# A change to a kernel

A Trainium2 kernel in Tile. Each change is traced through the code before it is run; then its result is given, and at the end why.

## The inputs

From the reference program:

~~~python
kernel_name = 'mk_gnn_preln_d2_gnn_r8_4c0f3e'
~~~

The reference program's inputs, by name, type and shape:

~~~text
x: float32 [12500, 160]
src: int32 [212500]
dst: int32 [212500]
edge_attr_16: float32 [212500, 16]
edge_attr_3: float32 [212500, 3]
edge_attr_4: float32 [212500, 4]
edge_attr_64: float32 [212500, 64]
node_vec1: float32 [12500, 1]
L0_gnn_Wfc1: float32 [16, 64]
L0_gnn_Wfc2: float32 [64, 192]
L0_gnn_Wsc0: float32 [64, 64]
L0_gnn_Wsc1: float32 [32, 32]
L0_gnn_Wl1_0: float32 [64, 64]
L0_gnn_Wl1_1: float32 [32, 32]
L0_gnn_Wl2_s: float32 [96, 64]
L0_gnn_Wl2_v: float32 [96, 32]
L0_gnn_Wa: float32 [96, 1]
L1_gnn_W_skip0: float32 [64, 96]
L1_gnn_W_skip1: float32 [32, 32]
L1_gnn_W_nl0: float32 [64, 64]
L1_gnn_W_nl1: float32 [32, 32]
L1_gnn_W_fc1: float32 [64, 64]
L1_gnn_W_fc2: float32 [64, 224]
L1_gnn_W_out_s: float32 [96, 96]
L1_gnn_W_out_v: float32 [128, 32]
~~~

## The kernel

This version passes the check below.

~~~python
import math
from contextlib import ExitStack
import concourse.bass as bass
import concourse.tile as tile
from concourse import mybir
from concourse.masks import make_identity
from concourse._compat import with_exitstack
F32 = mybir.dt.float32
BF16 = mybir.dt.bfloat16
I32 = mybir.dt.int32
AF = mybir.ActivationFunctionType
ALU = mybir.AluOpType
AX = mybir.AxisListType
PSUM = bass.MemoryType.PSUM
DRAM = bass.MemoryType.DRAM
P = 128
N = 12500
D = 160
S0, V1 = 64, 32
NB = 98
NP = P * NB
CB = 7
NCB = NB // CB
E = 212500
T = 1668
EP = T * P
PAD = N + 12
S = 3
NG = T // S
W = 32
HB = 160
HC = HB + 1
NQ = NG // 2
CQ = 2
G = 4
NQ1 = T // G
CT = 12
NCH = T // CT
CE = CT * P
CW = CT // S
K = 4
TR = NP
NT = NP + P
C0 = 385
C1 = 480
GV = 9
@with_exitstack
def gnn_kernel(ctx: ExitStack, tc: tile.TileContext, a, out):
    nc = tc.nc
    tt = nc.vector.tensor_tensor
    dram = ctx.enter_context(tc.tile_pool(name="dram", bufs=1, space=DRAM))
    const = ctx.enter_context(tc.tile_pool(name="const", bufs=1))
    fast = ctx.enter_context(ExitStack())
    res = fast.enter_context(tc.tile_pool(name="res", bufs=1))
    xr = res.tile([P, NB, D], F32, name="xr")
    xin = a["x"].rearrange("(p b) d -> p b d", b=NB)
    for c in range(NCB):
        nc.sync.dma_start(xr[:, c * CB:(c + 1) * CB, :], xin[:, c * CB:(c + 1) * CB, :])
    na = res.tile([P, NB], F32, name="na")
    nc.sync.dma_start(na, a["node_vec1"].rearrange("(p b) o -> p (b o)", b=NB))
    idx = {"src": res.tile([P, T], I32, name="idx_src")}
    nc.sync.dma_start(idx["src"], a["src_col"])
    where = res.tile([P, T], I32, name="where")
    fi = res.tile([P, NG], I32, name="fi")
    nc.sync.dma_start(fi, a["dst_ends"][0:1, :].to_broadcast([P, NG]))
    nw = res.tile([P, NCH], I32, name="nw")
    for k in range(CW):
        nc.sync.dma_start(nw[k * W:(k + 1) * W, :], a["win_first"][k:k + 1, :].to_broadcast([W, NCH]))
    ident = const.tile([P, P], F32, name="ident")
    make_identity(nc, ident)
    jp = const.tile([P, P], I32, name="jp")
    nc.gpsimd.iota(jp, pattern=[[1, P]], base=0, channel_multiplier=-1)
    before = const.tile([P, P], F32, name="before")
    nc.vector.tensor_scalar(before, jp, 0.0, None, op0=ALU.is_lt)
    tri = const.tile([P, 1], I32, name="tri")
    nc.gpsimd.iota(tri, pattern=[[1, 1]], base=TR, channel_multiplier=1)
    trash = const.tile([P, 1], F32, name="trash")
    nc.vector.tensor_copy(trash, tri)
    zero = const.tile([P, 4 * HC], F32, name="zero")
    nc.vector.memset(zero, 0.0)
    one = const.tile([P, 1], F32, name="one")
    nc.vector.memset(one, 1.0)
    oneb = const.tile([P, 1], BF16, name="oneb")
    nc.vector.memset(oneb, 1.0)
    wi = const.tile([P, W], I32, name="wi")
    nc.gpsimd.iota(wi, pattern=[[1, W]], base=0, channel_multiplier=0)
    inw = const.tile([P, W], F32, name="inw")
    nc.vector.tensor_copy(inw, wi)
    nf = res.tile([P, NCH], F32, name="nf")
    with tc.tile_pool(name="pm", bufs=1) as wk:
        pm = wk.tile([P, 1], I32, name="pm")
        nc.gpsimd.iota(pm, pattern=[[1, 1]], base=0, channel_multiplier=1)
        nc.vector.tensor_scalar(pm, pm, W - 1, None, op0=ALU.bitwise_and)
        tt(nf, nw, pm.to_broadcast([P, NCH]), ALU.add)
    def load(shape, src, name):
        t = const.tile(shape, F32, name=name)
        nc.scalar.dma_start(t, src)
        return t
    def scaled(t, s):
        nc.vector.tensor_scalar(t, t, s, None, op0=ALU.mult)
        return t
    w0_1 = const.tile([32, P], F32, name="w0_1")
    nc.vector.memset(w0_1, 0.0)
    w0_2 = const.tile([P, 192], F32, name="w0_2")
    for i in range(2):
        nc.scalar.dma_start(w0_1[i * 16:(i + 1) * 16, i * 64:(i + 1) * 64], a["L0_gnn_Wfc1"])
        for to, of, n in ((0, 64, 64), (64, 160, 32), (96, 0, 64), (160, 128, 32)):
            nc.scalar.dma_start(w0_2[i * 64:(i + 1) * 64, to:to + n], a["L0_gnn_Wfc2"][:, of:of + n])
    scaled(w0_1, 1.0 / 4.0)
    scaled(w0_2, 1.0 / 8.0)
    n0_s = const.tile([64, 2, 64], F32, name="n0_s")
    n0_v = const.tile([96, 2, 96], F32, name="n0_v")
    nc.vector.memset(n0_v, 0.0)
    for i, (s, v) in enumerate((("L0_gnn_Wl1_0", "L0_gnn_Wl1_1"), ("L0_gnn_Wsc0", "L0_gnn_Wsc1"))):
        nc.scalar.dma_start(n0_s[:, i, :], a[s])
        for m in range(3):
            nc.scalar.dma_start(n0_v[m * V1:(m + 1) * V1, i, m * V1:(m + 1) * V1], a[v])
    scaled(n0_s, 1.0 / 8.0)
    scaled(n0_v, 1.0 / math.sqrt(V1))
    o0_s = const.tile([96, 65], F32, name="o0_s")
    nc.scalar.dma_start(o0_s[:, 0:64], a["L0_gnn_Wl2_s"])
    nc.scalar.dma_start(o0_s[:, 64:65], a["L0_gnn_Wa"])
    scaled(o0_s[64:96], 1.0 / math.sqrt(3.0))
    o0_v = load([96, 32], a["L0_gnn_Wl2_v"], "o0_v")
    w1_1 = const.tile([P, P], F32, name="w1_1")
    nc.vector.memset(w1_1, 0.0)
    w1_2 = const.tile([P, 224], F32, name="w1_2")
    for i in range(2):
        nc.scalar.dma_start(w1_1[i * 64:(i + 1) * 64, i * 64:(i + 1) * 64], a["L1_gnn_W_fc1"])
        for to, of, n in ((0, 64, 64), (64, 0, 64), (128, 128, 32), (160, 192, 32), (192, 160, 32)):
            nc.scalar.dma_start(w1_2[i * 64:(i + 1) * 64, to:to + n], a["L1_gnn_W_fc2"][:, of:of + n])
    n1_s = const.tile([64, 160], F32, name="n1_s")
    nc.scalar.dma_start(n1_s[:, 0:64], a["L1_gnn_W_nl0"])
    nc.scalar.dma_start(n1_s[:, 64:160], a["L1_gnn_W_skip0"])
    n1_v = const.tile([96, 2, 96], F32, name="n1_v")
    nc.vector.memset(n1_v, 0.0)
    for i, v in enumerate(("L1_gnn_W_nl1", "L1_gnn_W_skip1")):
        for m in range(3):
            nc.scalar.dma_start(n1_v[m * V1:(m + 1) * V1, i, m * V1:(m + 1) * V1], a[v])
    o1_s = scaled(load([96, 96], a["L1_gnn_W_out_s"], "o1_s"), 1.0 / 32.0)
    o1_v = load([128, 32], a["L1_gnn_W_out_v"], "o1_v")
    scaled(o1_v[0:64], math.sqrt(3.0) / 32.0)
    scaled(o1_v[64:96], 1.0 / 32.0)
    scaled(o1_v[96:128], math.sqrt(1.5) / 32.0)
    ft0 = dram.tile([NP, D], F32, name="ft0")
    ft1 = dram.tile([NP, D], F32, name="ft1")
    sums = [dram.tile([NT, 4 * HC], F32, name=f"sums_{k}") for k in range(2)]
    acc1 = [dram.tile([NT, C1], F32, name=f"acc1_{k}") for k in range(K)]
    skip = dram.tile([NP, 192], F32, name="skip")
    def clear(t, cols, b0=0, n=NT // P):
        nc.sync.dma_start(t.rearrange("(p b) c -> p b c", p=P)[:, b0:b0 + n, :],
                          zero[:, None, :cols].to_broadcast([P, n, cols]))
    for k in range(2):
        clear(sums[k], 4 * HC)
    def blocks(t, c):
        return t[0:NP, :].rearrange("(p b) c -> p b c", b=NB)[:, c * CB:(c + 1) * CB, :]
    def stepped(v, i, by):
        ap = [list(x) for x in v.ap]
        ap[i][0] = by
        return bass.AP(tensor=v.tensor, offset=v.offset, ap=ap)
    def planes(v):
        return v.rearrange("p b (u m) -> p b m u", m=3)
    def split(v):
        return v.rearrange("p b (m u) -> p b m u", m=3)
    def normed(wk, xs, nb):
        mean = wk.tile([P, nb], F32, name="mean")
        nc.vector.tensor_reduce(mean, xs, AX.X, ALU.add)
        nc.vector.tensor_scalar(mean, mean, -1.0 / D, None, op0=ALU.mult)
        xc = wk.tile([P, nb, D], F32, name="xc", bufs=1)
        tt(xc[:, :, :S0], xs[:, :, :S0], mean[:, :, None].to_broadcast([P, nb, S0]), ALU.add)
        tt(split(xc[:, :, S0:]), planes(xs[:, :, S0:]),
           mean[:, :, None, None].to_broadcast([P, nb, 3, V1]), ALU.add)
        h = wk.tile([P, nb, D], F32, name="h")
        nc.scalar.activation(h, xc, AF.Square)
        var = wk.tile([P, nb], F32, name="var")
        nc.vector.tensor_reduce(var, h, AX.X, ALU.add)
        nc.vector.tensor_scalar(var, var, 1.0 / D, 1e-5, op0=ALU.mult, op1=ALU.add)
        nc.scalar.activation(var, var, AF.Sqrt)
        nc.vector.reciprocal(var, var)
        nc.vector.scalar_tensor_tensor(h, xc, 0.0, var[:, :, None].to_broadcast([P, nb, D]),
                                       op0=ALU.max, op1=ALU.mult)
        return h
    def node_chunk(wk, ps, xs, cb, emit):
        h = normed(wk, xs, cb)
        for b0 in range(0, cb, 4):
            nb = min(4, cb - b0)
            t0 = ps.tile([S0, 4, P], F32, name="t0", bufs=1)
            t1 = ps.tile([96, 4, P], F32, name="t1", bufs=1)
            for j in range(nb):
                nc.tensor.transpose(t0[:, j, :], h[:, b0 + j, :S0], ident)
                nc.tensor.transpose(t1[:, j, :], h[:, b0 + j, S0:], ident)
            h0 = wk.tile([S0, 4, P], F32, name="h0")
            h1 = wk.tile([96, 4, P], F32, name="h1")
            nc.vector.tensor_copy(h0[:, :nb], t0[:, :nb])
            nc.scalar.copy(h1[:, :nb], t1[:, :nb])
            for j in range(nb):
                emit(b0 + j, h0[:, j, :], h1[:, j, :])
    def first_maps(ps, h0, h1, f, x, an):
        nd = ps.tile([P, 2, D], F32, name="nd")
        nc.tensor.matmul(nd[:, :, :S0], h0, n0_s, start=True, stop=True)
        nc.tensor.matmul(nd[:, :, S0:], h1, n0_v, start=True, stop=True)
        nc.scalar.activation(f, nd[:, 0, :], AF.Copy, scale=an)
        x0, x1 = x[:, :S0], x[:, S0:].rearrange("p (u m) -> p u m", m=3)
        nc.vector.scalar_tensor_tensor(x0, nd[:, 1, :S0], an, x0, op0=ALU.mult, op1=ALU.add)
        nc.vector.scalar_tensor_tensor(
            x1, nd[:, 1, S0:].rearrange("p (m u) -> p u m", m=3), an, x1, op0=ALU.mult, op1=ALU.add)
    def second_maps(ps, h0, h1, f, sk):
        nd = ps.tile([P, 352], F32, name="nd")
        nc.tensor.matmul(nd[:, 0:64], h0, n1_s[:, 0:64], start=True, stop=True)
        nc.tensor.matmul(nd[:, 256:352], h0, n1_s[:, 64:160], start=True, stop=True)
        nc.tensor.matmul(nd[:, 64:256], h1, n1_v.rearrange("k i n -> k (i n)"), start=True, stop=True)
        nc.scalar.copy(f[:, 0:160], nd[:, 0:160])
        nc.scalar.copy(sk, nd[:, 160:352])
    with tc.tile_pool(name="nwk0", bufs=2) as wk, tc.tile_pool(name="nps0", bufs=2, space=PSUM) as ps:
        for c in range(NCB):
            f = wk.tile([P, CB, D], F32, name="f")
            def emit(b, h0, h1):
                n = c * CB + b
                first_maps(ps, h0, h1, f[:, b, :], xr[:, n, :], na[:, n:n + 1])
            node_chunk(wk, ps, xr[:, c * CB:(c + 1) * CB, :], CB, emit)
            nc.scalar.dma_start(blocks(ft0, c), f)
    def first_of(to, nd, node):
        nc.vector.tensor_scalar(nd, nd, 0.0, None, op0=ALU.is_equal)
        less = nd
        nc.vector.scalar_tensor_tensor(less, node, trash, nd, op0=ALU.subtract, op1=ALU.mult)
        nc.vector.tensor_scalar(to, less, trash, None, op0=ALU.add)
    def products(pr, wp, g, n):
        w = wp[:, 0:n].rearrange("p t (k u) -> p t k u", k=2)
        o = pr.rearrange("p t (k u) -> p t k u", k=2)
        tt(o[:, :, :, 0:S0], w[:, :, :, 0:S0], g[:, :, None, :S0].to_broadcast([P, n, 2, S0]), ALU.mult)
        tt(o[:, :, :, S0:].rearrange("p t k (m u) -> p t k m u", m=3),
           w[:, :, :, None, S0:96].to_broadcast([P, n, 2, 3, V1]),
           split(g[:, :, S0:])[:, :, None].to_broadcast([P, n, 2, 3, V1]), ALU.mult)
    def weights0(wp, hs, a_, n, keep):
        for j in range(n):
            keep(nc.tensor.matmul(wp[:, j].rearrange("p (k u) -> p k u", k=2)[:, :, 0:96],
                                  hs[a_ * 64:(a_ + 1) * 64, j * P:(j + 1) * P], w0_2[a_ * 64:(a_ + 1) * 64],
                                  start=True, stop=True))
    def keep(i):
        tc.keep_in_program_order(i)
    hidden = {"write": None}
    def row(gr, most):
        traced = nc.cur_bb.bb.instructions
        n = len(traced)
        v = nc.sync.value_load(fi[0:1, gr:gr + 1], min_val=0, max_val=most)
        if hidden["write"] is not None:
            for i in traced[n:]:
                if "TensorLoad" in type(i).__name__:
                    tc.add_manual_dep(i, hidden["write"].ins.name, mybir.DependencyInfo(
                        mybir.DependencyClass.NoSync, mybir.DependencyReason.DATA), reason="order")
        return v
    with ExitStack() as st:
        ep = st.enter_context(tc.tile_pool(name="ep0", bufs=1))
        ld = st.enter_context(tc.tile_pool(name="ld0", bufs=2))
        gp = st.enter_context(tc.tile_pool(name="gp0", bufs=6))
        wk = st.enter_context(tc.tile_pool(name="wk0", bufs=4))
        ps = st.enter_context(tc.tile_pool(name="ps0", bufs=1, space=PSUM))
        sh = ep.tile([P, T, 4], F32, name="sh")
        nc.sync.dma_start(sh, a["ea4"])
        dst = ep.tile([P, T], I32, name="dst")
        nc.sync.dma_start(dst, a["dst_col"])
        srcf = ep.tile([P, T], F32, name="srcf")
        nc.vector.tensor_copy(srcf, idx["src"])
        at = ep.tile([P, NG, S], F32, name="at")
        tt(at, dst.rearrange("p (g s) -> p g s", s=S),
           fi[:, :, None].to_broadcast([P, NG, S]), ALU.subtract)
        atf = at.rearrange("p g s -> p (g s)")
        def summed(gr, hit, fac, pr):
            ag = ps.tile([P, 2 * HB + 1], F32, name="ag", bufs=2)
            for j in range(S):
                keep(nc.tensor.matmul(ag[0:W, 2 * HB:], hit[:, j], oneb, start=j == 0, stop=j == S - 1))
            for j in range(S):
                keep(nc.tensor.matmul(ag[:, 0:2 * HB], fac[:, j].rearrange("p m w -> p (m w)"), pr[:, j, :],
                                      start=j == 0, stop=j == S - 1))
            so = wk.tile([P, HC], F32, name="so", bufs=4)
            nc.scalar.copy(so, ag[:, 0:HC])
            nc.scalar.copy(so[0:W], ag[0:W, HB:])
            n0 = row(gr, NP - W)
            hidden["write"] = nc.sync.dma_start(
                sums[gr % 2][bass.ds(n0, W), :].rearrange("n (m c) -> m n c", m=4), so)
        def hide(q):
            if q >= NQ:
                return
            if q % CQ == 0:
                hidden["ft"] = ld.tile([32, CQ * S * P], F32, name="ft")
                nc.sync.dma_start(hidden["ft"], a["ea16"][:, q * S * P:(q + CQ) * S * P])
            hp = ps.tile([P, S * P], F32, name="hp", bufs=2)
            keep(nc.tensor.matmul(hp, w0_1, hidden["ft"][:, q % CQ * S * P:(q % CQ + 1) * S * P],
                                  start=True, stop=True))
            hidden[q] = wk.tile([P, S * P], F32, name="hs")
            nc.scalar.activation(hidden[q], hp, AF.Silu)
        hide(0)
        last = None
        for gr in range(NG):
            q, a_ = divmod(gr, 2)
            t0 = gr * S
            g = gp.tile([P, S, D], F32, name="g")
            for j in range(S):
                nc.gpsimd.indirect_dma_start(
                    out=g[:, j, :], out_offset=None, in_=ft0[:, :],
                    in_offset=bass.IndirectOffsetOnAxis(ap=idx["src"][:, t0 + j:t0 + j + 1], axis=0))
            hit = wk.tile([P, S, W], BF16, name="hit")
            tt(hit, inw[:, None, :].to_broadcast([P, S, W]),
               atf[:, t0:t0 + S, None].to_broadcast([P, S, W]), ALU.is_equal)
            fac = wk.tile([P, S, 4, W], F32, name="fac")
            tt(fac, hit[:, :, None, :].to_broadcast([P, S, 4, W]),
               sh[:, t0:t0 + S, :, None].to_broadcast([P, S, 4, W]), ALU.mult)
            wp = ps.tile([P, S, 256], F32, name="wp", bufs=2)
            weights0(wp, hidden[q], a_, S, keep)
            if a_:
                hide(q + 1)
            if last:
                summed(*last)
            if gr % CW == 0:
                hidden["rows"] = ld.tile([P, CE], I32, name="rows")
                nc.sync.dma_start(hidden["rows"], a["src_row"][:, t0 * P:t0 * P + CE].to_broadcast([P, CE]))
                hidden["nd"] = wk.tile([P, CT], F32, name="nd", bufs=2)
            for j in range(S):
                u = gr % CW * S + j
                seen = wk.tile([P, P], F32, name="seen", bufs=2)
                nc.vector.scalar_tensor_tensor(seen, hidden["rows"][:, u * P:(u + 1) * P], srcf[:, t0 + j:t0 + j + 1],
                                               before, op0=ALU.is_equal, op1=ALU.mult,
                                               accum_out=hidden["nd"][:, u:u + 1])
            k, b0 = divmod(gr // CW * 3, NT // P)
            if gr % CW == 1 and k < K:
                clear(acc1[k], C1, b0, 3)
            if gr % CW == CW - 1:
                first_of(where[:, t0 + S - CT:t0 + S], hidden["nd"], srcf[:, t0 + S - CT:t0 + S])
            pr = wk.tile([P, S, 2 * HB], F32, name="pr")
            products(pr, wp, g, S)
            last = gr, hit, fac, pr
        summed(*last)
    def mapped(wk, ps, s, nv, wv, ws, v0=0):
        s0 = 0 if v0 else 3 * nv
        tp = ps.tile([P, 4, P], F32, name="tp")
        for m in range(3):
            nc.tensor.transpose(tp[:nv, m, :], s[:, v0 + m * nv:v0 + (m + 1) * nv], ident)
        nc.tensor.transpose(tp[:96, 3, :], s[:, s0:s0 + 96], ident)
        st = wk.tile([P, 4, P], F32, name="st")
        nc.scalar.copy(st[:nv, 0:3], tp[:nv, 0:3])
        nc.vector.tensor_copy(st[:96, 3], tp[:96, 3])
        n = 96 + ws.shape[1]
        y = ps.tile([P, n], F32, name="y")
        for m in range(3):
            nc.tensor.matmul(y[:, m * V1:(m + 1) * V1], st[:nv, m, :], wv, start=True, stop=True)
        nc.tensor.matmul(y[:, 96:n], st[:96, 3, :], ws, start=True, stop=True)
        return y
    def first_factor(al, cnt, nav):
        nc.vector.tensor_scalar(al, cnt, 1.0, None, op0=ALU.max)
        nc.vector.reciprocal(al, al)
        tt(al, al, nav, ALU.mult)
        tt(al, al, al, ALU.mult)
    def first_out(wk, y, al, x):
        by = wk.tile([P, 1], F32, name="by")
        nc.vector.tensor_scalar(by, y[:, 160:161], al, 1.0 / 96.0, op0=ALU.mult, op1=ALU.mult)
        x0, x1 = x[:, :S0], x[:, S0:].rearrange("p (u m) -> p u m", m=3)
        nc.vector.scalar_tensor_tensor(x0, y[:, 96:160], by, x0, op0=ALU.mult, op1=ALU.add)
        nc.vector.scalar_tensor_tensor(
            x1, y[:, 0:96].rearrange("p (m u) -> p u m", m=3), by, x1, op0=ALU.mult, op1=ALU.add)
    ok = const.tile([1, 1], I32, name="ok")
    with tc.tile_pool(name="okw", bufs=1) as wk, tc.tile_pool(name="okp", bufs=1, space=PSUM) as ps:
        bad = wk.tile([P, 1], F32, name="bad")
        e0 = wk.tile([P, T], I32, name="e0")
        e1 = wk.tile([P, T], I32, name="e1")
        nc.sync.dma_start(e0, a["dst_row"].rearrange("o (p t) -> (o p) t", p=P))
        nc.sync.dma_start(e1, a["dst_next"].rearrange("o (p t) -> (o p) t", p=P))
        fall = wk.tile([P, T], F32, name="fall")
        tt(fall, e1, e0, ALU.is_lt)
        nc.vector.tensor_reduce(bad, fall, AX.X, ALU.add)
        ends = wk.tile([1, 2, NG], I32, name="ends")
        nc.sync.dma_start(ends, a["dst_ends"].rearrange("(o k) g -> o k g", o=1))
        d = wk.tile([1, 2, NG], F32, name="d")
        tt(d[:, 0], ends[:, 1], ends[:, 0], ALU.subtract)
        nc.vector.tensor_scalar(d[:, 0], d[:, 0], W - 0.5, None, op0=ALU.is_gt)
        nc.vector.memset(d[:, 1], 0.0)
        tt(d[:, 1, 0:NG - 2], ends[:, 0, 2:NG], ends[:, 0, 0:NG - 2], ALU.subtract)
        nc.vector.tensor_scalar(d[:, 1, 0:NG - 4], d[:, 1, 0:NG - 4], W - 0.5, None, op0=ALU.is_lt)
        real = wk.tile([1, 2], F32, name="real")
        nc.vector.tensor_scalar(real, ends[:, 0, NG - 2:NG], N - 0.5, None, op0=ALU.is_lt)
        nc.vector.tensor_scalar(d[:, 1, NG - 4:NG - 2], d[:, 1, NG - 4:NG - 2], W - 0.5, None, op0=ALU.is_lt)
        tt(d[:, 1, NG - 4:NG - 2], d[:, 1, NG - 4:NG - 2], real, ALU.mult)
        over = wk.tile([1, 1], F32, name="over")
        nc.vector.tensor_reduce(over, d.rearrange("o k g -> o (k g)"), AX.X, ALU.add)
        tot = ps.tile([1, 1], F32, name="tot")
        nc.tensor.matmul(tot, bad, one, start=True, stop=True)
        tt(over, over, tot, ALU.add)
        nc.vector.tensor_copy(ok, over)
    with tc.tile_pool(name="nwk1", bufs=2) as wk, tc.tile_pool(name="nps1", bufs=2, space=PSUM) as ps:
        for c in range(NCB):
            rows = []
            for k in range(2):
                t = wk.tile([P, CB, 4 * HC], F32, name="rows", bufs=3)
                nc.sync.dma_start(t, blocks(sums[k], c))
                rows.append(t.rearrange("p b (m c) -> p b m c", m=4))
            s = wk.tile([P, CB, C0 - 1], F32, name="s")
            vec = split(s[:, :, 0:288])
            tt(vec[:, :, :, 0:S0], rows[0][:, :, 1:4, 0:S0], rows[1][:, :, 1:4, 0:S0], ALU.add)
            tt(vec[:, :, :, S0:96], split(rows[0][:, :, 0, S0:HB]), split(rows[1][:, :, 0, S0:HB]), ALU.add)
            tt(s[:, :, 288:352], rows[0][:, :, 0, 0:S0], rows[1][:, :, 0, 0:S0], ALU.add)
            dots = [rows[k][:, :, 1 + m, S0 + m * V1:S0 + (m + 1) * V1] for m in range(3) for k in range(2)]
            n1 = s[:, :, 352:384]
            tt(n1, dots[0], dots[1], ALU.add)
            for d in dots[2:]:
                tt(n1, n1, d, ALU.add)
            al = wk.tile([P, CB], F32, name="al")
            tt(al, rows[0][:, :, 0, HB], rows[1][:, :, 0, HB], ALU.add)
            first_factor(al, al, na[:, c * CB:(c + 1) * CB])
            for b in range(CB):
                y = mapped(wk, ps, s[:, b, :], 96, o0_v, o0_s)
                n = c * CB + b
                first_out(wk, y, al[:, b:b + 1], xr[:, n, :])
            f = wk.tile([P, CB, D], F32, name="f")
            sk = wk.tile([P, CB, 192], F32, name="sk")
            node_chunk(wk, ps, xr[:, c * CB:(c + 1) * CB, :], CB,
                       lambda b, h0, h1: second_maps(ps, h0, h1, f[:, b, :], sk[:, b, :]))
            nc.sync.dma_start(blocks(ft1, c), f)
            nc.sync.dma_start(blocks(skip, c), sk)
    def directions(su, r, ea, n):
        sq = su.tile([P, n, 3], F32, name="sq3")
        tt(sq, ea, ea, ALU.mult)
        no = su.tile([P, n], F32, name="no")
        nc.vector.tensor_reduce(no, sq, AX.X, ALU.add)
        nc.scalar.activation(no, no, AF.Sqrt)
        nc.vector.reciprocal(no, no)
        tt(r.rearrange("p m t -> p t m"), ea, no[:, :, None].to_broadcast([P, n, 3]), ALU.mult)
    def turned(r7, r, n, keep=lambda i: i):
        keep(nc.scalar.copy(r7[:, 0:6].rearrange("p (k m) t -> p k m t", m=3),
                            r[:, None, :, :].to_broadcast([P, 2, 3, n])))
        keep(nc.scalar.copy(r7[:, 6:7], r[:, 0:1]))
    def spread(xs, xv, g, keep=lambda i: i):
        keep(nc.scalar.copy(xs, g[:, :, 0:S0]))
        v = g[:, :, S0:D].rearrange("p t (m u) -> p m t u", u=V1)
        keep(nc.scalar.copy(xv[:, 0:6:2], v))
        keep(nc.scalar.copy(xv[:, 6:9:2], v[:, 0:2]))
    def second_messages(wk, wp, xs, xv, r7, n, keep=lambda i: i):
        def ttk(*args):
            keep(tt(*args))
        msg = wk.tile([P, n, S0 + C1], F32, name="msg", bufs=3 if n > 1 else 1)
        vec = split(msg[:, :, S0 + 96:])
        ttk(msg[:, :, 0:128].rearrange("p t (k u) -> p t k u", k=2),
           wp[:, :, 0:128].rearrange("p t (k u) -> p t k u", k=2),
           xs[:, :, None, :].to_broadcast([P, n, 2, S0]), ALU.mult)
        ttk(vec[:, :, :, 0:S0], msg[:, :, None, 0:S0].to_broadcast([P, n, 3, S0]),
           r7[:, 0:3, :, None].to_broadcast([P, 3, n, S0]).rearrange("p m t u -> p t m u"), ALU.mult)
        pp = wk.tile([P, 3, 3, n, V1], F32, name="pp", bufs=1)
        ttk(pp, stepped(xv[:, None, 0:6:2].to_broadcast([P, 3, 3, n, V1]), 1, 2 * n * V1),
           stepped(r7[:, None, 0:3, :, None].to_broadcast([P, 3, 3, n, V1]), 1, 2 * n), ALU.mult)
        dot = wk.tile([P, n, V1], F32, name="dot", bufs=1)
        ttk(wp[:, :, 0:V1], pp[:, 0, 0], pp[:, 0, 1], ALU.add)
        ttk(dot, wp[:, :, 0:V1], pp[:, 0, 2], ALU.add)
        ttk(msg[:, :, S0 + 64:S0 + 96], wp[:, :, 192:224], dot, ALU.mult)
        ttk(xv[:, 1:6:2], pp[:, 1], pp[:, 2], ALU.subtract)
        ttk(vec[:, :, :, S0:].rearrange("p t m (c u) -> p t m c u", u=V1),
           wp[:, :, None, 128:192].rearrange("p t o (c u) -> p t o c u", u=V1).to_broadcast([P, n, 3, 2, V1]),
           xv[:, 0:6].rearrange("p (m c) t u -> p t m c u", c=2), ALU.mult)
        return msg
    def alike(wk, rows, to, n, keep=lambda i: i):
        same = wk.tile([P, n, P], F32, name="same")
        keep(tt(same, rows.rearrange("p (t e) -> p t e", e=P), to[:, :, None].to_broadcast([P, n, P]),
                ALU.is_equal))
        return same
    def places(wk, rows, to, less, n):
        same = alike(wk, rows, to, n)
        dup = wk.tile([P, n, P], F32, name="dup")
        tt(dup, same, before[:, None, :].to_broadcast([P, n, P]), ALU.mult)
        nd = wk.tile([P, n], F32, name="ndup")
        nc.vector.tensor_reduce(nd, dup, AX.X, ALU.add)
        nc.vector.scalar_tensor_tensor(nd, nd, 0.0, less, op0=ALU.is_equal, op1=ALU.mult)
        where = wk.tile([P, n], I32, name="where", bufs=3)
        nc.vector.tensor_scalar(where, nd, trash, None, op0=ALU.add)
        return same, where
    with ExitStack() as st:
        ep = st.enter_context(tc.tile_pool(name="ep1", bufs=1))
        r = ep.tile([P, 3, T], F32, name="r")
        with tc.tile_pool(name="su1", bufs=2) as su:
            n = T // 12
            for i in range(12):
                ea = su.tile([P, n, 3], F32, name="ea")
                nc.sync.dma_start(ea, a["ea3"][:, i * n * 3:(i + 1) * n * 3])
                directions(su, r[:, :, i * n:(i + 1) * n], ea, n)
        ld = st.enter_context(tc.tile_pool(name="ld1", bufs=2))
        gp = st.enter_context(tc.tile_pool(name="gp1", bufs=3))
        wk = st.enter_context(tc.tile_pool(name="wk1", bufs=2))
        ps = st.enter_context(tc.tile_pool(name="ps1", bufs=1, space=PSUM))
        part = {}
        def sources(ch):
            if ch < NCH:
                part["rows", ch] = ld.tile([P, CE], I32, name="rows")
                nc.sync.dma_start(part["rows", ch], a["src_row"][:, ch * CE:(ch + 1) * CE].to_broadcast([P, CE]))
        def loads(ch):
            if ch >= NCH:
                return
            ft = ld.tile([P, CT // 2 * P], F32, name="ft")
            nc.sync.dma_start(ft, a["ea64"][:, ch * (CT // 2 * P):(ch + 1) * (CT // 2 * P)])
            to = ld.tile([P, S * P], I32, name="to")
            fw = ld.tile([P, D], F32, name="fw", bufs=3)
            for k in range(CW):
                e = ch * CE + k * S * P
                nc.sync.dma_start(to[k * W:(k + 1) * W, :], a["dst_row"][:, e:e + S * P].to_broadcast([W, S * P]))
                hidden["write"] = nc.sync.dma_start(fw[k * W:(k + 1) * W, :], ft1[bass.ds(row(ch * CW + k, NP - W), W), :])
            part["ft", ch], part["to", ch], part["fw", ch] = ft, to, fw
        def picks(ch):
            if ch < NCH:
                pick = ld.tile([P, S, P], F32, name="pick")
                keep(nc.vector.tensor_scalar(pick.rearrange("p t e -> p (t e)"), part["to", ch], nf[:, ch:ch + 1],
                                             None, op0=ALU.is_equal))
                part["pick", ch] = pick
        def hide(q):
            if q >= NQ1:
                return
            ch, k = divmod(q, CT // G)
            hp = ps.tile([P, 2 * P], F32, name="hp")
            keep(nc.tensor.matmul(hp, w1_1, part["ft", ch][:, k * 2 * P:(k + 1) * 2 * P], start=True, stop=True))
            part["hs", q] = wk.tile([P, 2 * P], F32, name="hs", bufs=3)
            keep(nc.scalar.activation(part["hs", q], hp, AF.Relu))
        def weights(q, c):
            if q >= NQ1:
                return
            if c == 0:
                part["wp", q] = ps.tile([P, G, 256], F32, name="wp", bufs=2)
            for h in range(2):
                keep(nc.tensor.matmul(part["wp", q][:, 2 * h + c, :224],
                                      part["hs", q][h * 64:(h + 1) * 64, c * P:(c + 1) * P],
                                      w1_2[h * 64:(h + 1) * 64], start=True, stop=True))
        def picked(q, i):
            if q >= NQ1:
                return
            ch, k = divmod(q, CT // G)
            if i == 0:
                part["xs", q] = gp.tile([P, G, S0], F32, name="xs")
                part["xv", q] = gp.tile([P, GV, G, V1], F32, name="xv")
            cut = S - k * G % S
            lo, hi = (cut, G) if i else (0, cut)
            gs = ps.tile([P, S, D], F32, name="gs")
            for j in range(lo, hi):
                u, v = divmod(k * G + j, S)
                keep(nc.tensor.matmul(gs[:, j - lo, :], part["pick", ch][u * W:(u + 1) * W, v, :],
                                      part["fw", ch][u * W:(u + 1) * W, :], start=True, stop=True))
            spread(part["xs", q][:, lo:hi], part["xv", q][:, :, lo:hi], gs[:, 0:hi - lo], keep)
        def turns(q):
            if q < NQ1:
                few = part["wp", q][:, 0, 224:256].rearrange("p (c t) -> p c t", t=G)
                turned(few[:, 0:7], r[:, :, q * G:(q + 1) * G], G, keep)
                keep(nc.scalar.copy(few[:, 7], idx["src"][:, q * G:(q + 1) * G]))
                part["few", q] = few
        def scattered(q, j, same, msg):
            sm = ps.tile([P, C1], F32, name="sm", bufs=2)
            keep(nc.tensor.matmul(sm, same[:, j, :], msg[:, j, S0:], start=True, stop=True))
            o = wk.tile([P, C1], F32, name="o", bufs=8)
            keep(nc.scalar.copy(o, sm))
            t = q * G + j
            nc.gpsimd.indirect_dma_start(
                out=acc1[t % K][:, :], out_offset=bass.IndirectOffsetOnAxis(ap=where[:, t:t + 1], axis=0),
                in_=o, in_offset=None, compute_op=ALU.add)
        sources(0)
        loads(0)
        loads(1)
        picks(0)
        picks(1)
        for q in range(4):
            hide(q)
        for q in range(3):
            if q < 2:
                weights(q, 0)
                weights(q, 1)
                turns(q)
            picked(q, 0)
            picked(q, 1)
        for q in range(NQ1):
            ch, k = divmod(q, CT // G)
            t0 = q * G
            if k == 0:
                sources(ch + 1)
                loads(ch + 2)
            if (q + 4) % (CT // G) == 0:
                picks((q + 4) // (CT // G))
            same = alike(wk, part["rows", ch][:, k * G * P:(k + 1) * G * P], part["few", q][:, 7], G, keep)
            msg = second_messages(wk, part["wp", q], part["xs", q], part["xv", q], part["few", q][:, 0:7], G, keep)
            scattered(q, 0, same, msg)
            weights(q + 2, 0)
            scattered(q, 1, same, msg)
            picked(q + 3, 0)
            weights(q + 2, 1)
            scattered(q, 2, same, msg)
            picked(q + 3, 1)
            turns(q + 2)
            scattered(q, 3, same, msg)
            hide(q + 4)
    def second_out(wk, s, xs, n):
        sig = wk.tile([P, n, 96], F32, name="sig")
        nc.scalar.activation(sig, s[:, :, 96:192], AF.Sigmoid)
        tt(s[:, :, 96:160], s[:, :, 96:160], sig[:, :, 0:64], ALU.mult)
        tt(split(s[:, :, 0:96]), split(s[:, :, 0:96]), sig[:, :, None, 64:96].to_broadcast([P, n, 3, V1]), ALU.mult)
        y = wk.tile([P, n, D], F32, name="yo")
        tt(y[:, :, :S0], xs[:, :, :S0], s[:, :, 96:160], ALU.add)
        tt(planes(y[:, :, S0:]), planes(xs[:, :, S0:]), split(s[:, :, 0:96]), ALU.add)
        return y
    with tc.tile_pool(name="fwk", bufs=2) as wk, tc.tile_pool(name="fps", bufs=2, space=PSUM) as ps:
        for c in range(NCB):
            s = wk.tile([P, CB, 192], F32, name="s")
            nc.sync.dma_start(s, blocks(skip, c))
            half = []
            for i in range(0, K, 2):
                t = wk.tile([P, 2, CB, C1], F32, name="half", bufs=3)
                for k in range(2):
                    nc.sync.dma_start(t[:, k], blocks(acc1[i + k], c))
                half.append(t)
            a0 = half[0]
            for t in half[1:]:
                tt(a0, a0, t, ALU.add)
            tt(a0[:, 0], a0[:, 0], a0[:, 1], ALU.add)
            for b in range(CB):
                y = mapped(wk, ps, a0[:, 0, b, :], 128, o1_v, o1_s, 96)
                tt(s[:, b, :], y, s[:, b, :], ALU.add)
            y = second_out(wk, s, xr[:, c * CB:(c + 1) * CB, :], CB)
            nc.sync.dma_start(out.rearrange("(p b) d -> p b d", b=NB)[:, c * CB:(c + 1) * CB, :], y)
    fast.close()
    gft0 = dram.tile([NP, D], F32, name="gft0")
    gft1 = dram.tile([NP, D], F32, name="gft1")
    gx = dram.tile([NP, D], F32, name="gx")
    gskip = dram.tile([NP, 192], F32, name="gskip")
    gacc0 = dram.tile([NT, C0], F32, name="gacc0")
    gacc1 = dram.tile([NT, C1], F32, name="gacc1")
    def column(flat, e):
        return flat[:, bass.ds(e, P)].rearrange("o (p c) -> (o p) c", c=1)
    def general_tile(wk, ps, e, at, to, table, fcols, hs, w2, wn, acc, cols, message):
        ia = wk.tile([P, 1], I32, name="ia")
        nc.sync.dma_start(ia, column(a[at + "_row"], e))
        it = wk.tile([P, 1], I32, name="it")
        nc.sync.dma_start(it, column(a[to + "_row"], e))
        rows = wk.tile([P, P], I32, name="rows")
        nc.sync.dma_start(rows, a[to + "_row"][:, bass.ds(e, P)].to_broadcast([P, P]))
        g = wk.tile([P, 1, fcols], F32, name="g")
        nc.gpsimd.indirect_dma_start(out=g[:, 0, :], out_offset=None, in_=table[:, :],
                                     in_offset=bass.IndirectOffsetOnAxis(ap=ia, axis=0))
        less = wk.tile([P, 1], F32, name="less")
        nc.vector.tensor_scalar(less, it, trash, None, op0=ALU.subtract)
        same, where = places(wk, rows, it, less, 1)
        wp = ps.tile([P, 1, 256], F32, name="wp")
        nc.tensor.matmul(wp[:, 0, :wn], hs, w2, start=True, stop=True)
        msg = message(wp, g)
        sm = ps.tile([P, cols], F32, name="sm")
        nc.tensor.matmul(sm, same[:, 0, :], msg[:, 0, msg.shape[2] - cols:], start=True, stop=True)
        o = wk.tile([P, cols], F32, name="o")
        nc.scalar.copy(o, sm)
        nc.gpsimd.indirect_dma_start(out=acc[:, :], out_offset=bass.IndirectOffsetOnAxis(ap=where, axis=0),
                                     in_=o, in_offset=None, compute_op=ALU.add)
    flag = nc.values_load(ok[0:1, 0:1], min_val=0, max_val=1 << 20)
    with tc.If(flag > 0):
        with tc.tile_pool(name="gwk", bufs=1) as wk, tc.tile_pool(name="gps", bufs=1, space=PSUM) as ps:
            clear(gacc0, C0)
            clear(gacc1, C1)
            w2p = wk.tile([64, 192], F32, name="w2p")
            nc.sync.dma_start(w2p, a["L0_gnn_Wfc2"])
            scaled(w2p, 1.0 / 8.0)
            with tc.For_i(0, NB) as b:
                x = wk.tile([P, 1, D], F32, name="x")
                nc.sync.dma_start(x[:, 0, :], a["x"][bass.ds(b * P, P), :])
                nav = wk.tile([P, 1], F32, name="nav")
                nc.sync.dma_start(nav, a["node_vec1"][bass.ds(b * P, P), :])
                f = wk.tile([P, D], F32, name="f")
                node_chunk(wk, ps, x, 1, lambda _, h0, h1: first_maps(ps, h0, h1, f, x[:, 0, :], nav))
                nc.sync.dma_start(gft0[bass.ds(b * P, P), :], f)
                nc.sync.dma_start(gx[bass.ds(b * P, P), :], x[:, 0, :])
            with tc.For_i(0, NQ) as q:
                ft = wk.tile([32, S * P], F32, name="ft0")
                nc.sync.dma_start(ft, a["ea16"][:, bass.ds(q * (S * P), S * P)])
                sh = wk.tile([P, 2 * S, 4], F32, name="shg")
                nc.sync.dma_start(sh.rearrange("p t c -> p (t c)"), a["ea4"][:, bass.ds(q * (2 * S * 4), 2 * S * 4)])
                for a_ in range(2):
                    hp = ps.tile([64, S * P], F32, name="hp")
                    nc.tensor.matmul(hp, w0_1[:, a_ * 64:(a_ + 1) * 64], ft, start=True, stop=True)
                    hs = wk.tile([64, S * P], F32, name="hs")
                    nc.scalar.activation(hs, hp, AF.Silu)
                    for j in range(S):
                        t = a_ * S + j
                        def message(wp, g):
                            s_ = sh[:, t:t + 1, :]
                            msg = wk.tile([P, 1, C0], F32, name="msg0")
                            vec = split(msg[:, :, 0:288])
                            e1 = split(g[:, :, S0:])
                            we = wk.tile([P, 1, 2, S0], F32, name="we")
                            tt(we, wp[:, :, 0:128].rearrange("p t (k u) -> p t k u", k=2),
                               g[:, :, None, :S0].to_broadcast([P, 1, 2, S0]), ALU.mult)
                            shb = s_[:, :, 1:4, None]
                            tt(vec[:, :, :, 0:64], we[:, :, 1:2, :].to_broadcast([P, 1, 3, S0]),
                               shb.to_broadcast([P, 1, 3, S0]), ALU.mult)
                            tt(msg[:, :, 288:352], we[:, :, 0, :], s_[:, :, 0:1].to_broadcast([P, 1, S0]), ALU.mult)
                            ev = wk.tile([P, 1, 3, V1], F32, name="ev")
                            tt(ev, e1, shb.to_broadcast([P, 1, 3, V1]), ALU.mult)
                            dot = wk.tile([P, 1, V1], F32, name="dot")
                            tt(dot, ev[:, :, 0, :], ev[:, :, 1, :], ALU.add)
                            tt(dot, dot, ev[:, :, 2, :], ALU.add)
                            tt(msg[:, :, 352:384], wp[:, :, 160:192], dot, ALU.mult)
                            w2s = wk.tile([P, 1, V1], F32, name="w2s")
                            tt(w2s, wp[:, :, 128:160], s_[:, :, 0:1].to_broadcast([P, 1, V1]), ALU.mult)
                            tt(vec[:, :, :, 64:96], w2s[:, :, None, :].to_broadcast([P, 1, 3, V1]), e1, ALU.mult)
                            nc.vector.memset(msg[:, :, 384:385], 1.0)
                            return msg
                        general_tile(wk, ps, q * (2 * S * P) + t * P, "src", "dst", gft0, D,
                                     hs[:, j * P:(j + 1) * P], w2p, 192, gacc0, C0, message)
            with tc.For_i(0, NB) as b:
                s = wk.tile([P, C0], F32, name="s0")
                nc.sync.dma_start(s, gacc0[bass.ds(b * P, P), :])
                x = wk.tile([P, 1, D], F32, name="x")
                nc.sync.dma_start(x[:, 0, :], gx[bass.ds(b * P, P), :])
                nav = wk.tile([P, 1], F32, name="nav")
                nc.sync.dma_start(nav, a["node_vec1"][bass.ds(b * P, P), :])
                al = wk.tile([P, 1], F32, name="al")
                first_factor(al, s[:, 384:385], nav)
                first_out(wk, mapped(wk, ps, s, 96, o0_v, o0_s), al, x[:, 0, :])
                f = wk.tile([P, D], F32, name="f1")
                sk = wk.tile([P, 192], F32, name="sk")
                node_chunk(wk, ps, x, 1, lambda _, h0, h1: second_maps(ps, h0, h1, f, sk))
                nc.sync.dma_start(gft1[bass.ds(b * P, P), :], f)
                nc.sync.dma_start(gskip[bass.ds(b * P, P), :], sk)
                nc.sync.dma_start(gx[bass.ds(b * P, P), :], x[:, 0, :])
            with tc.For_i(0, T // G) as q:
                ft = wk.tile([P, 2 * P], F32, name="ft1")
                nc.sync.dma_start(ft, a["ea64"][:, bass.ds(q * (2 * P), 2 * P)])
                ea = wk.tile([P, G, 3], F32, name="ea")
                nc.sync.dma_start(ea.rearrange("p t c -> p (t c)"), a["ea3"][:, bass.ds(q * (G * 3), G * 3)])
                r = wk.tile([P, 3, G], F32, name="r")
                directions(wk, r, ea, G)
                hp = ps.tile([P, 2 * P], F32, name="hp")
                nc.tensor.matmul(hp, w1_1, ft, start=True, stop=True)
                hs = wk.tile([P, 2 * P], F32, name="hs1")
                nc.scalar.activation(hs, hp, AF.Relu)
                for j in range(G):
                    h, c = divmod(j, 2)
                    def message(wp, g):
                        xs = wk.tile([P, 1, S0], F32, name="xs")
                        xv = wk.tile([P, GV, 1, V1], F32, name="xv")
                        spread(xs, xv, g)
                        r7 = wk.tile([P, 7, 1], F32, name="r7")
                        turned(r7, r[:, :, j:j + 1], 1)
                        return second_messages(wk, wp, xs, xv, r7, 1)
                    general_tile(wk, ps, q * (G * P) + j * P, "dst", "src", gft1, D,
                                 hs[h * 64:(h + 1) * 64, c * P:(c + 1) * P], w1_2[h * 64:(h + 1) * 64],
                                 224, gacc1, C1, message)
            with tc.For_i(0, NB) as b:
                s = wk.tile([P, 1, 192], F32, name="s1")
                nc.sync.dma_start(s[:, 0, :], gskip[bass.ds(b * P, P), :])
                agg = wk.tile([P, C1], F32, name="agg")
                nc.sync.dma_start(agg, gacc1[bass.ds(b * P, P), :])
                x = wk.tile([P, 1, D], F32, name="x")
                nc.sync.dma_start(x[:, 0, :], gx[bass.ds(b * P, P), :])
                tt(s[:, 0, :], mapped(wk, ps, agg, 128, o1_v, o1_s, 96), s[:, 0, :], ALU.add)
                y = second_out(wk, s, x, 1)
                nc.sync.dma_start(out[bass.ds(b * P, P), :], y[:, 0, :])
def kernel(**inputs):
    import numpy as np
    import concourse.bacc as bacc
    from concourse.bass_utils import run_bass_kernel_spmd
    def padded(v, rows, fill):
        v = np.asarray(v)
        return np.concatenate([v, np.full((rows - v.shape[0], *v.shape[1:]), fill, v.dtype)])
    def columns(v):
        v = v.reshape(T, P, *v.shape[1:])
        return np.ascontiguousarray(np.swapaxes(v, 0, 1)).reshape(P, -1)
    arrays = {k: np.ascontiguousarray(v) for k, v in inputs.items() if k[:2] in ("L0", "L1")}
    arrays["x"] = padded(inputs["x"], NP, 0)
    arrays["node_vec1"] = padded(inputs["node_vec1"], NP, 0)
    for n in ("src", "dst"):
        v = padded(inputs[n], EP, PAD)
        arrays[n + "_col"] = columns(v)
        arrays[n + "_row"] = v.reshape(1, EP)
    arrays["dst_next"] = np.append(v[1:], v[-1:]).reshape(1, EP)
    arrays["dst_ends"] = np.ascontiguousarray(v.reshape(NG, S * P)[:, [0, -1]].T)
    arrays["win_first"] = np.ascontiguousarray(arrays["dst_ends"][0].reshape(NCH, CW).T)
    arrays["ea4"] = columns(padded(inputs["edge_attr_4"], EP, 0))
    arrays["ea3"] = columns(padded(inputs["edge_attr_3"], EP, 1))
    v = padded(inputs["edge_attr_16"], EP, 0).reshape(NQ, 2, S * P, 16)
    arrays["ea16"] = np.ascontiguousarray(v.transpose(1, 3, 0, 2)).reshape(32, NQ * S * P)
    v = padded(inputs["edge_attr_64"], EP, 0).reshape(NQ1, 2, 2 * P, 64)
    arrays["ea64"] = np.ascontiguousarray(v.transpose(1, 3, 0, 2)).reshape(P, NQ1 * 2 * P)
    nc = bacc.Bacc("TRN2", target_bir_lowering=False, num_devices=1)
    aps = {k: nc.dram_tensor("in_" + k, v.shape, mybir.dt.from_np(v.dtype), kind="ExternalInput").ap()
           for k, v in arrays.items()}
    out = nc.dram_tensor("out", (NP, D), F32, kind="ExternalOutput").ap()
    with tile.TileContext(nc) as tc:
        gnn_kernel(tc, aps, out)
    r = run_bass_kernel_spmd(nc, [{"in_" + k: v for k, v in arrays.items()}], core_ids=[0])
    return r.results[0]["out"][:N]
~~~

## The check

Each version is built for the chip and then run in the instruction-level simulator with its race detector on. The run must end, and the outputs must be finite and agree with the reference within bounds. A version can fail by a data race, a semaphore race, a deadlock, NaN or inf, wrong values, a read of memory that it has not written, or a refusal by the build. The simulator fills memory that was never written with NaN and refuses most reads of bytes that still belong to an earlier tile. Tile gives a tile its slot at its first write; tiles of one tag take their slots in the order in which the code first writes them, while other ready work may be reordered; a deadlock over slots is found when the kernel is built.

## Change 1, to the kernel above

~~~diff
--- before.py
+++ after.py
@@ -32,6 +32,7 @@
 HC = HB + 1
 NQ = NG // 2
 CQ = 2
+HALF = (0, 1, 5), (2, 3, 4)
 G = 4
 NQ1 = T // G
 CT = 12
@@ -231,10 +232,11 @@
         tt(o[:, :, :, S0:].rearrange("p t k (m u) -> p t k m u", m=3),
            w[:, :, :, None, S0:96].to_broadcast([P, n, 2, 3, V1]),
            split(g[:, :, S0:])[:, :, None].to_broadcast([P, n, 2, 3, V1]), ALU.mult)
-    def weights0(wp, hs, a_, n, keep):
-        for j in range(n):
+    def weights0(wp, hs, a_, keep):
+        for j in (0, 2, 1):
+            h, c = [(h, HALF[h].index(a_ * S + j)) for h in range(2) if a_ * S + j in HALF[h]][0]
             keep(nc.tensor.matmul(wp[:, j].rearrange("p (k u) -> p k u", k=2)[:, :, 0:96],
-                                  hs[a_ * 64:(a_ + 1) * 64, j * P:(j + 1) * P], w0_2[a_ * 64:(a_ + 1) * 64],
+                                  hs[h * 64:(h + 1) * 64, c * P:(c + 1) * P], w0_2[h * 64:(h + 1) * 64],
                                   start=True, stop=True))
     def keep(i):
         tc.keep_in_program_order(i)
@@ -266,15 +268,17 @@
            fi[:, :, None].to_broadcast([P, NG, S]), ALU.subtract)
         atf = at.rearrange("p g s -> p (g s)")
         def summed(gr, hit, fac, pr):
-            ag = ps.tile([P, 2 * HB + 1], F32, name="ag", bufs=2)
+            ag = ps.tile([P, HC], F32, name="ag")
             for j in range(S):
-                keep(nc.tensor.matmul(ag[0:W, 2 * HB:], hit[:, j], oneb, start=j == 0, stop=j == S - 1))
+                keep(nc.tensor.matmul(ag[:, 0:HB], fac[:, j].rearrange("p m w -> p (m w)"), pr[:, j, 0:HB],
+                                      start=j == 0, stop=j == S - 1))
             for j in range(S):
-                keep(nc.tensor.matmul(ag[:, 0:2 * HB], fac[:, j].rearrange("p m w -> p (m w)"), pr[:, j, :],
-                                      start=j == 0, stop=j == S - 1))
-            so = wk.tile([P, HC], F32, name="so", bufs=4)
-            nc.scalar.copy(so, ag[:, 0:HC])
-            nc.scalar.copy(so[0:W], ag[0:W, HB:])
+                keep(nc.tensor.matmul(ag[0:W, 0:HB], fac[:, j, 0], pr[:, j, HB:], start=j == 0, stop=j == S - 1))
+            for j in range(S):
+                keep(nc.tensor.matmul(ag[0:W, HB:], hit[:, j], oneb, start=j == 0, stop=j == S - 1))
+            so = sos[gr % 6]
+            nc.scalar.copy(so[:, 0:HB], ag[:, 0:HB])
+            nc.scalar.copy(so[0:W, HB:], ag[0:W, HB:])
             n0 = row(gr, NP - W)
             hidden["write"] = nc.sync.dma_start(
                 sums[gr % 2][bass.ds(n0, W), :].rearrange("n (m c) -> m n c", m=4), so)
@@ -284,15 +288,23 @@
             if q % CQ == 0:
                 hidden["ft"] = ld.tile([32, CQ * S * P], F32, name="ft")
                 nc.sync.dma_start(hidden["ft"], a["ea16"][:, q * S * P:(q + CQ) * S * P])
-            hp = ps.tile([P, S * P], F32, name="hp", bufs=2)
+            hp = ps.tile([P, S * P], F32, name="hp")
             keep(nc.tensor.matmul(hp, w0_1, hidden["ft"][:, q % CQ * S * P:(q % CQ + 1) * S * P],
                                   start=True, stop=True))
             hidden[q] = wk.tile([P, S * P], F32, name="hs")
             nc.scalar.activation(hidden[q], hp, AF.Silu)
+        def weights(gr):
+            if gr < NG:
+                hidden["wp", gr] = ps.tile([P, S, 256], F32, name="wp", bufs=3)
+                weights0(hidden["wp", gr], hidden[gr // 2], gr % 2, keep)
+        sos = [ep.tile([P, HC], F32, name=f"so_{k}") for k in range(6)]
+        for so in sos:
+            nc.vector.memset(so[:, HB:], 0.0)
         hide(0)
-        last = None
+        hide(1)
+        weights(0)
+        weights(1)
         for gr in range(NG):
-            q, a_ = divmod(gr, 2)
             t0 = gr * S
             g = gp.tile([P, S, D], F32, name="g")
             for j in range(S):
@@ -305,12 +317,12 @@
             fac = wk.tile([P, S, 4, W], F32, name="fac")
             tt(fac, hit[:, :, None, :].to_broadcast([P, S, 4, W]),
                sh[:, t0:t0 + S, :, None].to_broadcast([P, S, 4, W]), ALU.mult)
-            wp = ps.tile([P, S, 256], F32, name="wp", bufs=2)
-            weights0(wp, hidden[q], a_, S, keep)
-            if a_:
-                hide(q + 1)
-            if last:
-                summed(*last)
+            weights(gr + 2)
+            if gr % 2 == 0:
+                hide(gr // 2 + 2)
+            pr = wk.tile([P, S, 2 * HB], F32, name="pr")
+            products(pr, hidden["wp", gr], g, S)
+            summed(gr, hit, fac, pr)
             if gr % CW == 0:
                 hidden["rows"] = ld.tile([P, CE], I32, name="rows")
                 nc.sync.dma_start(hidden["rows"], a["src_row"][:, t0 * P:t0 * P + CE].to_broadcast([P, CE]))
@@ -326,10 +338,6 @@
                 clear(acc1[k], C1, b0, 3)
             if gr % CW == CW - 1:
                 first_of(where[:, t0 + S - CT:t0 + S], hidden["nd"], srcf[:, t0 + S - CT:t0 + S])
-            pr = wk.tile([P, S, 2 * HB], F32, name="pr")
-            products(pr, wp, g, S)
-            last = gr, hit, fac, pr
-        summed(*last)
     def mapped(wk, ps, s, nv, wv, ws, v0=0):
         s0 = 0 if v0 else 3 * nv
         tp = ps.tile([P, 4, P], F32, name="tp")
@@ -673,7 +681,7 @@
                     hs = wk.tile([64, S * P], F32, name="hs")
                     nc.scalar.activation(hs, hp, AF.Silu)
                     for j in range(S):
-                        t = a_ * S + j
+                        t = HALF[a_][j]
                         def message(wp, g):
                             s_ = sh[:, t:t + 1, :]
                             msg = wk.tile([P, 1, C0], F32, name="msg0")
@@ -770,8 +778,8 @@
     arrays["win_first"] = np.ascontiguousarray(arrays["dst_ends"][0].reshape(NCH, CW).T)
     arrays["ea4"] = columns(padded(inputs["edge_attr_4"], EP, 0))
     arrays["ea3"] = columns(padded(inputs["edge_attr_3"], EP, 1))
-    v = padded(inputs["edge_attr_16"], EP, 0).reshape(NQ, 2, S * P, 16)
-    arrays["ea16"] = np.ascontiguousarray(v.transpose(1, 3, 0, 2)).reshape(32, NQ * S * P)
+    v = padded(inputs["edge_attr_16"], EP, 0).reshape(NQ, 2 * S, P, 16)[:, HALF]
+    arrays["ea16"] = np.ascontiguousarray(v.transpose(1, 4, 0, 2, 3)).reshape(32, NQ * S * P)
     v = padded(inputs["edge_attr_64"], EP, 0).reshape(NQ1, 2, 2 * P, 64)
     arrays["ea64"] = np.ascontiguousarray(v.transpose(1, 3, 0, 2)).reshape(P, NQ1 * 2 * P)
     nc = bacc.Bacc("TRN2", target_bir_lowering=False, num_devices=1)
~~~

### Trace

1. Hunks in order.
   - `HALF = (0, 1, 5), (2, 3, 4)` is a new module constant.
   - `weights0` loses `n`, visits j as 0, 2, 1 and picks the hidden half `h` and column block `c` from HALF. It writes tag `wp`.
   - `summed`: `ag` shrinks to [P, 161] with one buffer, has three matmul groups, and `so` comes from six fixed tiles.
   - `hide`: `hp` drops to one buffer.
   - New `weights(gr)` has tag `wp` with bufs=3. New `sos` tiles sit in `ep`, with a memset of column 160. The prologue is hide(0), hide(1), weights(0), weights(1).
   - Loop: weights(gr+2), hide(gr//2+2) on even gr, products, then summed(gr) in the same trip. The old tail is removed.
   - General path: `t = HALF[a_][j]`. Host: `ea16` is packed by HALF.

2. Host packing. `reshape(NQ, 2 * S, P, 16)` is [278, 6, 128, 16], and 278*768 = 213504 = EP. Indexing with `[:, HALF]` uses a 2x3 integer array and gives [278, 2, 3, 128, 16]. `transpose(1, 4, 0, 2, 3)` gives [2, 16, 278, 3, 128], reshaped to [32, 106752]. Row h*16+feature, column q*384+c*128+p therefore holds tile HALF[h][c] of group q. `w0_1` is block diagonal, so `hs` partitions h*64 to h*64+63 at column block c are the hidden values of that tile.

3. Does `weights0` pick the matching block?
   - a_=0: j=0 is tile 0, (h,c)=(0,0). j=2 is tile 2, (1,0). j=1 is tile 1, (0,1).
   - a_=1: j=0 is tile 3, (1,1). j=2 is tile 5, (0,2). j=1 is tile 4, (1,2).
   
   The operands are `hs[h * 64:(h + 1) * 64, c * P:(c + 1) * P]` and `w0_2[h * 64:...]`, both starting on the same partition. The `w0_2` rows are duplicated for both halves by the load loop, so the values are those wanted for edge tile gr*3+j.

4. A `wp` tile now mixes two row tiles. Do they write one bank? The Trainium skill's PSUM page warns that TensorE writes from different row tiles into one bank collide. Slice j covers bytes j*1024 to j*1024+1023, so j=0 and j=1 share the first bank and j=2 starts the second. For a_=0 the first bank sees h=0 twice and the second h=1. For a_=1 the first bank sees h=1 twice and the second h=0. No bank holds both row tiles within a tile. A reused slot has its earlier matmuls finished before `products` read them, and the new writes wait for that read. The grouping in HALF closes this.

5. PSUM space. `ag` is 644 bytes, one bank. `hp` is 1536 bytes, one bank. `wp` is 3072 bytes, two banks, times three is six. The total is 8 of 8.

6. Accumulation in `ag`. Group one writes `ag[:, 0:HB]` from `pr[:, j, 0:HB]`. Group two writes `ag[0:W, 0:HB]` with start on j=0, so partitions 0 to 31 are overwritten. Is that loss of data? The old code ended with `so[0:W]` copied from `ag[0:W, HB:]`, which is factor m=0 times the second half of `pr`, and discarded the first half there. The new group computes exactly `fac[:, j, 0]` times `pr[:, j, HB:]`, so the overwrite is the old selection.
   
   Bits: group two's start clears quadrant 0 after group one's stop. j=1 and j=2 then find set bits on columns 0 to 159 and add. Group three starts on column 160 and clears quadrant 0 again, but groups one and two have no matmul left. Its own j=1, 2 find the bit set by j=0. All contract over 128 partitions, so they are one row tile, and matmuls complete in program order with `keep` on each.

7. Operand legality: `fac[:, j, 0]` is [128, 32] fp32 against fp32 [128, 160], and hit with oneb is bf16 with bf16. The output starts at partition 0. All are legal.

8. Can ScalarE read `ag` while group three writes that bank? Both copies are traced after the third group, and same-bank pairs on two engines are serialised within a tensor. With one buffer, summed(gr+1) waits for both copies of gr.

9. `so` bytes. Is anything unwritten when the DMA sends all 161 columns? Columns 0 to 159 come from `nc.scalar.copy(so[:, 0:HB], ag[:, 0:HB])`. Column 160 on partitions 0 to 31 comes from the second copy. On 32 to 127 it comes from `nc.vector.memset(so[:, HB:], 0.0)`, once per tile and never overwritten. Reuse at gr=6 writes so_0 again, which the DMA of gr=0 read; that is a tracked write after read on the same tile. The later reader uses column HB only for m=0 (`rows[0][:, :, 0, HB]`), so zeros elsewhere are harmless.

10. Pipeline indices.
    - Prologue: hidden[0], hidden[1], wp 0 and 1.
    - gr=0: weights(2) reads hidden[1], then hide(2), products on wp 0, summed(0).
    - gr=1: weights(3) needs the slot of wp 0, whose reader products(0) is already traced, and reads hidden[1].
    - gr=2: weights(4) reads hidden[2], made at gr=0. Then hide(3) runs.
    - gr=300: weights(302) reads hidden[151], made at gr=298.
    - gr=553: weights(555) reads hidden[277], made by hide(277) at gr=550.
    - gr=554: weights(556) and hide(279) return at once.
    
    Every key exists before its read.

11. Buffer cycles. `hs` has four slots with about two live: hide(gr//2+2) takes the slot of q-4, whose last weights came long before. `hp`: hide(1) waits for the Silu of hide(0), which waits only for an earlier matmul. `wp` and `ag` waits also point backward in program order: weights(gr+2) needs products(gr-1), and summed(gr) needs products(gr) and the copies of gr-1. On TensorE the kept order is weights, hide, summed, and no item needs a later one. `ft` reloads at even q, and hide(q+1) uses the same tile. The last slice ends at 278*384, in bounds.

12. The sums write. `row(gr, NP - W)` still takes each group in order, and the NoSync edge points to the preceding write. Overlapping windows go to `sums[gr % 2]` in the same order, tracked as before. The sync queue holds ft and rows loads, which need only older releases.

13. Names. The inner `weights` is rebound later by the ep1 `def weights(q, c)`, after its last use. `q, a_` are unused in the rest of the loop. `weights0` has just the one caller. `sos` is bound before summed runs.

14. General path. Half a_ of `w0_1` gives hidden values for tiles HALF[a_]. `t = HALF[a_][j]` selects the `sh` column and the edge offset, while `hs[:, j * P:...]` selects the block. t ranges over 0 to 5 once each, and message is called within its own iteration.

15. SBUF growth: six `so` against four at about 672 padded bytes, so 1344 more. Adding the live pools gives res 79904, const 10848, ep0 with sos 50784, ld0 18432, gp0 11520 and wk0 29568. That is 201056 against about 212,800, so it fits.

16. Weighing. No step left a fault. The riskiest new access is the pair of row tiles inside one `wp` tile, closed by HALF putting the odd tile always at j=2, in the second bank. Next is the overwrite of `ag[0:W, 0:HB]`, closed by the old final copy to `so[0:W]`. The forecast is a pass; what doubt remains lies in scheduling with a single `ag` and `hp` buffer.

Verdict before the run: it passes the check (chance of passing: 90 in 100).

### Result

The version passed the check. It also gave the right result on a Trainium2 chip.

## Why change 1 passed

A near version read memory that it had not written, or went out of bounds:

~~~text
RuntimeError: Attempt to read data for psum tensor ag_1453 (id: 161) accessed memory that's partially uninitialized
~~~

From that version to this one:

~~~diff
--- before.py
+++ after.py
@@ -277,6 +277,7 @@
             for j in range(S):
                 keep(nc.tensor.matmul(ag[0:W, HB:], hit[:, j], oneb, start=j == 0, stop=j == S - 1))
-            so = wk.tile([P, HC], F32, name="so")
-            nc.scalar.copy(so, ag)
+            so = sos[gr % 6]
+            nc.scalar.copy(so[:, 0:HB], ag[:, 0:HB])
+            nc.scalar.copy(so[0:W, HB:], ag[0:W, HB:])
             n0 = row(gr, NP - W)
             hidden["write"] = nc.sync.dma_start(
@@ -297,4 +298,7 @@
                 hidden["wp", gr] = ps.tile([P, S, 256], F32, name="wp", bufs=3)
                 weights0(hidden["wp", gr], hidden[gr // 2], gr % 2, keep)
+        sos = [ep.tile([P, HC], F32, name=f"so_{k}") for k in range(6)]
+        for so in sos:
+            nc.vector.memset(so[:, HB:], 0.0)
         hide(0)
         hide(1)
~~~

The place that could most easily break is column 160 of `ag`. `ag` is now [P, HC], and that column is written only by `ag[0:W, HB:]`, so on partitions 0 to 31; partitions 32 to 127 never get it.

The near version ran `nc.scalar.copy(so, ag)` over all 128 partitions and 161 columns. That includes 96 words that no matmul wrote, and the message names an `ag` tensor as "partially uninitialized". It does not print the reading instruction, but in the printed lines that copy is the only read covering them. The passing version reads `ag[:, 0:HB]` and `ag[0:W, HB:]`, exactly the written shape.

The DMA still sends all of `so`, so column 160 on the upper partitions needs a writer. `nc.vector.memset(so[:, HB:], 0.0)` supplies it once for each of six fixed tiles, and later copies leave those 96 words alone. The later count reads `rows[k][:, :, 0, HB]`, the m=0 plane from partitions 0 to 31, so the zeros never enter a sum.

The old kernel also copied its column 160 in full, but there a 320-column matmul had written it on every partition. The deciding rule, no read of unwritten PSUM, is the checker's, shown by the message.

The mixed row tiles in `wp` are held apart by `HALF`: j=0 and 1 share one half and one bank, and j=2 has the next. The PSUM skill page gives that bank rule.

The trace in hindsight. The forecast was right. Step 9 decided it: it traced every word of `so` that the DMA sends and closed column 160 on partitions 32 to 127 with the memset. It covered the source side only implicitly, by listing the two split copies; it did not say that a full copy of `ag` would read unwritten PSUM. Step 4 closed the row-tile bank risk. Recounted: 8 PSUM banks, 201056 SBUF bytes, and hide(277) at gr=550. The run settles the doubt left in step 16 about single `ag` and `hp` buffers: the build found no slot deadlock. The chip run gave the right result.

To carry over. When a change narrows a matmul so that it fills a PSUM column on only some partitions, compare every later copy of that tile with the written rectangle, and find a writer for each word of the copied-to tile that a DMA then sends.
